# A change to a kernel

A Trainium2 kernel in raw Bass. Each change is traced through the code before it is run; then its result is given, and at the end why.

## The inputs

From the reference program:

~~~python
kernel_name = 'mk_adaln_d1_jaxref_r8_0bcd7a'
~~~

The reference program's inputs, by name, type and shape:

~~~text
L0_attn_x: float32 [2, 1024, 256]
L0_attn_W_qkvz: float32 [12288, 256]
L0_attn_W_ba: float32 [64, 256]
L0_attn_conv_w: float32 [8192, 4]
L0_attn_dt_bias: float32 [32]
L0_attn_A_log: float32 [32]
L0_attn_norm_w: float32 [128]
L0_attn_W_out: float32 [256, 4096]
L0_ffn_gate_weight: float32 [8, 256]
L0_ffn_gate_up_weights: float32 [8, 352, 256]
L0_ffn_down_weights: float32 [8, 256, 176]
L0_ffn_shared_gate_up: float32 [704, 256]
L0_ffn_shared_down: float32 [256, 352]
L0_c: float32 [2, 256]
L0_wmod: float32 [256, 1536]
~~~

## The kernel

This version passes the check below. Parts that the changes do not touch are left out, as marked.

~~~python
from contextlib import ExitStack
import numpy as np
import concourse.bass as bass
from concourse import mybir
F32 = mybir.dt.float32
F16 = mybir.dt.float16
BF16 = mybir.dt.bfloat16
ALU = mybir.AluOpType
ACT = mybir.ActivationFunctionType
AX_X = mybir.AxisListType.X
P = 128
BATCH, SEQ, DM = 2, 1024, 256
TOK = BATCH * SEQ
KT = DM // P
HQK, RATIO, HD = 16, 2, 128
HV = HQK * RATIO
CH = 128
NCH = SEQ // CH
UNITS = NCH * RATIO
GU = 8
NG = UNITS // GU
HALVES = HQK * BATCH
TAPS = 4
EPS_LN, EPS_RMS = 1e-5, 1e-6
C_T, C_X = 64.0, 4096.0
BS = 16
NB_ = P // BS
SIZES = [16, 32, 64]
LV = len(SIZES)
NX = 2 * LV
NLO = 4 * (LV - 1)
NT_EV = NLO + 2
SOLVE = 18
NE, FE, FS = 8, 176, 352
PARTS = 3
FALL = NE * FE + FS
FT = -(-FALL // P)
BLK = 512
NBLK = TOK // BLK
TILES = ["k", "q", "v0", "v1"]
TILE_COL = {"q": 0, "k": 1, "v0": 2, "v1": 3}
ORDER = {
    "pe":
        "Ba.0 P.k Bb.0 P.q Bc.0 Ba.1 R.0 R.1 Bb.1 Z.0 Bc.1 P.v0 Ba.2 S.q K.0 K.1 Bb.2 Z.1 Bc.2 KK.0 Ba.3 KK.1 KK.2 "
        "Bb.3 KK.3 Bc.3 P.v1 Ba.4 V.0 V.1 Bb.4 V.2 Bc.4 Z.2 V.3 Ba.5 O.0 Bb.5 Z.3 Bc.5 O.1 Ba.6 Bb.6 X.1.0 Bc.6 "
        "X.1.1 Ba.7 M.1.0 Y.0.1 Bb.7 X.2.0 M.1.1 Bc.7 Y.0.0 X.2.1 M.2.0 O.2 O.3 X.3.0 M.2.1 Y.1.1 X.3.1 M.3.0 Y.1.0 "
        "M.3.1",
    "act":
        "gates Ba.0 P.k Bb.0 P.q conv.k Bc.0 Ba.1 R.0 R.1 Bb.1 Z.0 conv.q decay P.v0 Ba.2 K.0 K.1 Bb.2 conv.v0 Bc.1 "
        "Z.1 Ba.3 KK.0 Bb.3 KK.1 Bc.2 P.v1 KK.2 Bc.3 conv.v1 Ba.4 V.0 V.1 Bb.4 V.2 Z.2 D V.3 Ba.5 Bc.4 Bb.5 KK.3 "
        "O.0 Bc.5 Ba.6 Bb.6 X.1.0 O.1 Bc.6 Z.3 Ba.7 X.1.1 M.1.0 Bb.7 X.2.0 M.1.1 Bc.7 M.2.0 X.2.1 O.2 O.3 X.3.0 "
        "M.2.1 X.3.1 M.3.0 M.3.1",
    "dve":
        "Ba.0 decay conv.k Bc.0 Ba.1 conv.q Be.0 Bc.1 norm_k Ba.2 conv.v0 cols Bc.2 KK.0 Ba.3 KK.1 S.q KK.2 KK.3 "
        "Be.1 Be.2 Bc.3 conv.v1 Ba.4 D Bc.4 Ba.5 Be.3 Be.4 Bc.5 Ba.6 X.1.0 Bc.6 Ba.7 X.1.1 Be.5 M.1.0 X.2.0 Be.6 "
        "Bc.7 M.1.1 Y.0.0 Y.0.1 Be.7 X.2.1 M.2.0 X.3.0 M.2.1 Y.1.1 X.3.1 Y.1.0",
    "pool":
        "Bc.0 norm_k decay Bc.1 KK.0 Bc.2 zero.0 I.0 cols KK.1 KK.2 Bc.3 zero.1 Bc.4 I.1 KK.3 X.1.0 Bc.5 Bc.6 X.1.1 "
        "X.2.0 Bc.7 X.2.1 X.3.0 X.3.1",
}
def half_order(engine):
    return [tuple(int(part) if part.isdigit() else part for part in word.split(".")) for word in ORDER[engine].split()]
STAGE_B = {"Ba", "Bb", "Bc", "Be", "Z", "O", "Y"}
def bank_fills(step):
    return {"P": [(*step, 0), (*step, 1)], "R": [step], "V": [step], "KK": [step], "K": [step],
            "Z": [step], "O": [step], "Y": [step]}.get(step[0], [])
class Half:
    def __init__(self, r, b, a=True, bb=True):
        self.r, self.b, self.a, self.bb = r, b, a, bb
        self.pa, self.pb = (b + 1) % 2, b % 2
        self.later = b >= 0
        fills = [f for s in self.steps("pe") for f in bank_fills(s)]
        self.fill = {f: i for i, f in enumerate(fills)}
        self.per_bank = sum(len(bank_fills(s)) for s in half_order("pe")) // 2
        self.bank_base = sum(len(bank_fills(s)) for s in half_order("pe") if s[0] not in STAGE_B) // 2
    def steps(self, engine):
        return [s for s in half_order(engine) if (self.bb if s[0] in STAGE_B else self.a)]
    def A(self, per, k):
        return self.r * (2 * per) + ((self.b + 1) * per + k)
    def B(self, per, k):
        return self.r * (2 * per) + (self.b * per + k)
    def before(self):
        return self.r * 2 + (self.b + 1)
    def loads_a(self, per):
        return self.r * per + ((self.b + 1) // 2 + 1) * per
    def loads_b(self, per):
        return self.r * per + (self.b // 2 + 1) * per
    def bank(self, fill):
        return self.fill[fill] % 2
    def latest(self, fills, own=None):
        every = [*fills, own] if own else fills
        return [f for f in fills
                if not any(self.fill[f] < self.fill[g] and self.bank(f) == self.bank(g) for g in every)]
    def nth(self, fill):
        i = self.fill[fill] // 2 + 1
        if not self.later:
            return i
        return self.r * (2 * self.per_bank) + (self.bank_base + self.b * self.per_bank + i)
def blocks(t, s, g, part, odd):
    cols = t[:, part, g * GU:(g + 1) * GU, :]
    return cols.rearrange("p u (q two e) -> p u q two e", two=2, e=s)[:, :, :, odd, :]
def build(nc, d_x, d_wqkv, d_wz, d_wo, d_conv, d_wba, d_dt, d_alog, d_norm, d_c, d_wmod,
          d_gate, d_wg, d_wu, d_wd, d_cst, d_lmask, d_ipat, d_expert, d_lower, out):
    rows_dram = nc.dram_tensor("gate_rows", (HALVES, UNITS * CH), F32).ap()
    cols_dram = nc.dram_tensor("gate_columns", (HALVES, P, 2, UNITS), F32).ap()
    n_dram = nc.dram_tensor("n_rows", (UNITS, P + 1, P), F32).ap()
    t_dram = nc.dram_tensor("block_inverses", (2, 2, UNITS, NB_, BS, BS), F16).ap()
    with ExitStack() as keep:
        def sb(name, shape, dt=F32, ctx=keep):
            return ctx.enter_context(nc.sbuf_tensor(name, shape, dt))
        def sem(name):
            return keep.enter_context(nc.semaphore(name))
# ... lines 113 to 117 left out
        def layernorm_sems(tag):
            return {k: sem(f"{tag}_{k}") for k in
                    ("mean", "xc", "sq", "var", "ve", "sd", "newton", "diag", "wide", "xn", "h")}
# ... lines 121 to 137 left out
        def ln_act(act, s, xc, xc_sq, small):
            for n in range(NBLK):
                act.wait_ge(s["xc"], n + 1)
                nc.scalar.activation(xc_sq[:, :, n * BLK:(n + 1) * BLK], xc[:, :, n * BLK:(n + 1) * BLK],
                                     ACT.Square).then_inc(s["sq"], 1)
            act.wait_ge(s["ve"], 1)
            nc.scalar.activation(small[:, 1], small[:, 0], ACT.Sqrt).then_inc(s["sd"], 1)
        def ln_dve(dve, s, src, xc, diag, small, ps_mean, ps_var, shift, scale):
            for n in range(NBLK):
                dve.wait_ge(s["mean"], n + 1)
                nc.vector.tensor_tensor(xc[:, :, n * BLK:(n + 1) * BLK], src[:, :, n * BLK:(n + 1) * BLK],
                                        ps_mean[:, n, :].unsqueeze(1).to_broadcast([P, KT, BLK]),
                                        ALU.subtract).then_inc(s["xc"], 1)
            ve, sd = small[:, 0], small[:, 1]
            dve.wait_ge(s["var"], 1)
# ... lines 153 to 164 left out
            for t in range(TOK // P):
                ins = nc.vector.tensor_scalar(diag[:, t * P:(t + 1) * P], ident, small[:, 1, t:t + 1], None, ALU.mult)
                if t % (BLK // P) == BLK // P - 1:
                    ins.then_inc(s["diag"], 1)
            for n in range(NBLK):
                dve.wait_ge(s["wide"], n + 1)
# ... lines 171 to 200 left out
        with ExitStack() as c1:
# ... lines 202 to 213 left out
            NT = TOK // P
# ... lines 215 to 226 left out
            psA = c1.enter_context(nc.psum_tensor("psA1", [P, 4, BLK], F32))
            psB = c1.enter_context(nc.psum_tensor("psB1", [P, 4, BLK], F32))
# ... lines 229 to 275 left out
            def _(act):
                act.wait_ge(s_loadc, 32)
                nc.scalar.activation(scT[:], cT[:], ACT.Silu).then_inc(s_silu, 1)
                ln_act(act, s_ln, xc, xsq, small)
                act.wait_ge(s_load, 64)
                nc.scalar.activation(eA[:], alog[:], ACT.Exp).then_inc(s_eA, 1)
                act.wait_ge(s_chain, 3)
                nc.scalar.activation(uu[:], ab[:], ACT.Exp, scale=-1.0).then_inc(s_u, 1)
                for b in range(BATCH):
                    ps = psA[:, b, :].rearrange("p (c y k h) -> p c y k h", c=NCH, y=2, h=RATIO)
                    nc.scalar.activation(pack_v[:, b, 1], ps[:, :, 0], ACT.Sigmoid).then_inc(s_beta, 1)
            @block.gpsimd
            def _(pool):
                nc.gpsimd.memset(neghalf[:], -0.5).then_inc(s_half, 1)
                nc.gpsimd.memset(accT[:], 0.0).then_inc(s_half, 1)
            @block.vector
            def _(dve):
                dve.wait_ge(s_mod, 1)
                steps = [0]
                def link(ins):
                    steps[0] += 1
                    ins.then_inc(s_link, 1)
                    dve.wait_ge(s_link, steps[0])
                link(nc.vector.tensor_copy(mod[:].rearrange("p m k b -> p (m k b)"), psB[:, 0, 0:6 * KT * BATCH]))
                for m in (1, 4):
                    link(nc.vector.tensor_scalar(mod[:, m], mod[:, m], 1.0, None, ALU.add))
                for i, m in enumerate((2, 5)):
                    link(nc.vector.tensor_scalar(gneg[:, 0], mod[:, m], -1.0, None, ALU.mult))
                    link(nc.vector.tensor_tensor(gneg[:, 1], mod[:, m], gneg[:, 0], ALU.max))
                    link(nc.vector.tensor_scalar(gneg[:, 0], mod[:, m], 0.0, 2.0, ALU.is_ge, ALU.mult))
                    link(nc.vector.tensor_scalar(gneg[:, 0], gneg[:, 0], -1.0, None, ALU.add))
                    link(nc.vector.scalar_tensor_tensor(mod[:, m], gneg[:, 1], 0.25, gneg[:, 0], ALU.max, ALU.mult))
# ... lines 308 to 312 left out
                count = [0]
                def step(ins):
                    count[0] += 1
                    ins.then_inc(s_chain, 1)
                    dve.wait_ge(s_chain, count[0])
                a_ps = psA[:, 0:2, :].rearrange("p b (c y h) -> p (b c) y h", c=NCH, y=2)[:, :, 1, :]
# ... lines 319 to 343 left out
                    nc.vector.tensor_copy(rows[:, q, :], psA[:, q, 0:P]).then_inc(s_rowsv, 1)
        s_init = sem("constants_set")
        s_mask = sem("masks_loaded")
        s_alone = sem("waits_alone")
        half_done = {e: sem(f"half_done_{e}") for e in ("pe", "act", "dve", "pool")}
        ld_w = [sem(f"weights_loaded{i}") for i in range(2)]
        ld_zo = [sem(f"zo_loaded{i}") for i in range(2)]
        ld_gb = sem("rows_loaded")
        full = [sem(f"bank{i}_full") for i in range(2)]
        free = [sem(f"bank{i}_free") for i in range(2)]
        s_conv = sem("conv_steps")
        s_silu2 = sem("silu_done")
        s_sqr = sem("squares_ready")
        s_col = sem("col_steps")
        s_colp = sem("col_pool_steps")
        s_exp = sem("exp_done")
        s_diff = sem("diff_ready")
        s_dec = sem("decay_ready")
        s_slc = sem("slc_ready")
        s_kn = sem("norm_k_steps")
        s_kp = sem("norm_k_root")
        s_nh = sem("n_high")
        s_nl = sem("n_low")
        s_xi = sem("xf_identity")
        s_xh = sem("xi_high")
        s_xl = sem("xi_low")
        s_tlo = sem("t_low")
        s_att = sem("att_ready")
        s_qsum = sem("q_sums")
        s_msq = sem("msq_ready")
        s_ttf = sem("tt_summed")
        s_nscaled = sem("n_scaled")
        s_nst = sem("n_stored")
        s_nblk = sem("blocks_gathered")
        s_solve = sem("block_solve_steps")
        s_wh = sem("block_inverse_split")
        s_wt = sem("block_inverse_transposed")
# ... lines 381 to 400 left out
        with ExitStack() as c2:
            def sb2(name, shape, dt=F32):
                return sb(name, shape, dt, ctx=c2)
            qk = [sb2(f"qk{i}", [P, 2, SEQ]) for i in range(2)]
            ktok = [sb2(f"ktok{i}", [P, NCH, HD]) for i in range(2)]
            vs = [sb2(f"vs{i}", [P, NCH, RATIO, HD]) for i in range(2)]
            TT = [sb2(f"TT{i}", [P, UNITS, P]) for i in range(2)]
            att = [sb2(f"att{i}", [P, UNITS, P]) for i in range(2)]
            Tw = sb2("Tw", [P, UNITS, P])
            T16 = Tw[:].bitcast(F16).rearrange("p u i -> p (u i)").rearrange("p (z u i) -> p z u i", z=2, i=P)
            N16 = sb2("N16", [P, 2, UNITS, P], F16)
            XI = [sb2(f"XI{i}", [P, 2, GU, P], F16) for i in range(LV)]
            gb = sb2("gb", [P, UNITS, P])
            raw = [sb2(f"raw{i}", [P, TAPS - 1 + SEQ]) for i in range(2)]
            vT = sb2("vT", [P, RATIO, SEQ])
            TT16 = vT[:].bitcast(F16).rearrange("p r (u i) -> p r u i", i=P)
            XF = [raw[g][:, 4:4 + GU * 64].rearrange("p (u i) -> p u i", u=GU) for g in range(NG)]
            sqr = [N16[:, g].bitcast(F32).rearrange("p u i -> p (u i)") for g in range(2)]
            NB = sb2("NB", [P, BS * BS])
            W = sb2("W", [P, BS * BS])
            PR = sb2("PR", [P, 512])
            XR = sb2("XR", [P, 64])
            WH = sb2("WH", [P, 2, 2, BS, BS], F16)
            def square(t, offset, *dims):
                return bass.AP(t[:].tensor, t[:].offset + offset, [t[:].ap[0], *[list(d) for d in dims]])
            zs = [sb2(f"zs{i}", [P, 2, RATIO * HD]) for i in range(2)]
            onT = sb2("onT", [P, RATIO, BLK])
            wq = [sb2(f"wq{i}", [P, KT, 4 * HD]) for i in range(2)]
            wz = [sb2(f"wz{i}", [P, KT, RATIO * HD]) for i in range(2)]
            wo = [sb2(f"wo{i}", [P, RATIO, DM]) for i in range(2)]
            cw = [sb2(f"cw{i}", [P, 4, TAPS]) for i in range(2)]
            col = [sb2(f"col{i}", [P, 2, UNITS]) for i in range(2)]
            lmask = sb2("lmask", [P, LV, 64], mybir.dt.uint8)
            ones = sb2("ones", [P, 1])
            ipat = sb2("ipat", [P, LV, 64], F16)
            expo = sb2("expo", [P, NCH])
            msq = sb2("msq", [P, NCH])
            pw = sb2("pw", [P, NCH])
            ssk = sb2("ssk", [P, NCH])
            rk = sb2("rk", [P, NCH])
            nsc = sb2("nsc", [P, UNITS])
            sc = [sb2(f"sc{i}", [P, UNITS]) for i in range(2)]
            slc = [sb2(f"slc{i}", [P, UNITS]) for i in range(2)]
            eg = [sb2(f"eg{i}", [P, UNITS]) for i in range(2)]
            neg = [sb2(f"neg{i}", [P, UNITS]) for i in range(2)]
            egl = [sb2(f"egl{i}", [P, UNITS]) for i in range(2)]
            rq = [sb2(f"rq{i}", [P, NCH]) for i in range(2)]
            rq2 = [sb2(f"rq2{i}", [P, NCH]) for i in range(2)]
            S = sb2("S", [P, RATIO * HD])
            R = sb2("R", [P, RATIO * HD])
# ... lines 451 to 457 left out
            def ps2(name):
                return c2.enter_context(nc.psum_tensor(name, [P, BLK], F32))
# ... lines 460 to 463 left out
            def run_halves(eng, name, step, first=None):
                def one(h):
                    for s in h.steps(name):
                        step(h, s)
                    eng.drain().then_inc(half_done[name], 1)
                one(Half(0, -1, bb=False))
                with eng.Fori(0, HALVES // 2 - 1) as r:
                    one(Half(r, 0))
                    one(Half(r, 1))
                one(Half(HALVES // 2 - 1, 0))
                one(Half(HALVES // 2 - 1, 1, a=False))
            def constants(eng):
                eng.wait_ge(s_init, 7 + 2 * LV)
            def waited_alone(eng):
                eng.sem_inc(s_alone, 1)
            @block.sync
            def _(sp):
# ... lines 481 to 484 left out
                def blocks_step(h):
                    for i in range(4):
                        sp.wait_ge(s_nscaled, h.A(4, i + 1))
                        sp.dma_start(n_dram[4 * i:4 * i + 4, 0:P, :].rearrange("u j i -> j u i"),
                                     gb[:, 4 * i:4 * i + 4, :]).then_inc(s_nst, 16)
                    sp.wait_ge(s_nst, h.A(64, 64))
                    sp.dma_start(NB[:].rearrange("p (k r) -> p k r", r=BS),
                                 bass.AP(n_dram.tensor, 0, [[BS * P + BS, UNITS * NB_], [P, BS], [1, BS]])
                                 ).then_inc(s_nblk, 16)
                    sp.wait_ge(s_wh, h.A(2, 2))
# ... lines 495 to 497 left out
                    for y_, (t, stored, landed) in enumerate(((T16, s_tst, s_t16), (TT16, s_ttst, s_tt16))):
                        sp.wait_ge(s_zero, h.A(2, y_ + 1))
                        waited_alone(sp)
                        sp.wait_ge(stored, h.A(16, 16))
                        for k in range(NB_):
# ... lines 503 to 505 left out
                for kh, b in ((0, 0), (0, 1)):
                    sp.dma_start(wq[b][:], d_wqkv[kh]).then_inc(ld_w[b], 16)
                    sp.dma_start(cw[b][:], d_conv[kh]).then_inc(ld_w[b], 16)
                    sp.dma_start(col[b][:], cols_dram[BATCH * kh + b]).then_inc(ld_w[b], 16)
                    if b == 0:
                        sp.dma_start(gb[:].rearrange("p u t -> p (u t)"),
# ... lines 512 to 544 left out
            def _(pe):
                mm = nc.tensor.matmul
                def fill(h, f):
                    i = h.bank(f)
                    if h.later or h.nth(f) > 1:
                        pe.wait_ge(free[i], h.nth(f) - 1)
                    return pp[i], full[i]
                def step(h, s):
# ... lines 553 to 623 left out
                    elif kind == "M":
# ... lines 625 to 629 left out
                        if x or h.later:
                            pe.wait_ge(s_tlo, h.A(NLO, min(2 * x, NLO)))
                            if x in (0, NX - 1):
                                pe.wait_ge(s_tev, h.A(NT_EV, 2 * x - (x == NX - 1)))
                        size = SIZES[l - 1]
                        xi = XI[l - 1]
                        def product(half, k, z, t):
                            for u in range(GU):
                                cols = slice(u * 64, (u + 1) * 64)
                                flags = dict(start=(k == 0 and u == 0), stop=(k == 2 and u == GU - 1))
                                if half == 0:
                                    last = mm(ta[:, cols], TT16[:, t, g * GU + u, :], blocks(xi, size, 0, z, 0)[:, u],
                                              **flags)
                                else:
                                    last = mm(tb[:, cols], xi[:, z, u, :], blocks(TT16, size, g, t, 1)[:, u], **flags)
                            return last
# ... lines 646 to 680 left out
                    elif kind == "Z":
                        ps, done = fill(h, s)
                        if s[1] == 0:
                            pe.wait_ge(ld_zo[b], h.loads_b(32))
# ... lines 685 to 690 left out
                    elif kind == "O":
                        ps, done = fill(h, s)
                        pe.wait_ge(s_on, h.B(8, 2 * s[1] + 2))
                        for r in range(RATIO):
# ... lines 695 to 698 left out
                    elif kind == "Y":
                        ps, done = fill(h, s)
                        for f in h.latest([("O", 2 * s[1]), ("O", 2 * s[1] + 1)], own=s):
                            pe.wait_ge(free[h.bank(f)], h.nth(f))
# ... lines 703 to 710 left out
            def _(act):
                def content(h, f):
                    act.wait_ge(full[h.bank(f)], h.nth(f))
                    return pp[h.bank(f)], free[h.bank(f)]
                def step(h, s):
                    kind, a, b = s[0], h.pa, h.pb
                    if kind == "P":
# ... lines 718 to 727 left out
                        for hf in range(2):
                            ps, done = content(h, (*s, hf))
                            at = TAPS - 1 + hf * BLK
                            nc.scalar.activation(raw[i % 2][:, at:at + BLK], ps[:], ACT.Copy).then_inc(done, 1)
                    elif kind == "conv":
                        i = TILES.index(s[1])
                        act.wait_ge(s_conv, h.A(16, 4 * i + 4))
                        t = {"k": qk[a][:, 1, :], "q": qk[a][:, 0, :], "v0": vT[:, 0, :], "v1": vT[:, 1, :]}[s[1]]
                        nc.scalar.activation(t, t, ACT.Silu).then_inc(s_silu2, 1)
                        if i == 1:
                            if h.later:
                                act.wait_ge(half_done["pe"], h.before())
                            act.wait_ge(s_silu2, h.A(4, 2))
                            nc.scalar.activation(sqr[1], t, ACT.Square).then_inc(s_sqr, 1)
                    elif kind == "gates":
                        act.wait_ge(ld_gb, h.A(16, 16))
                        act.wait_ge(ld_w[a], h.loads_a(48))
                        if h.later:
                            act.wait_ge(half_done["dve"], h.before())
                        nc.scalar.activation(egl[a][:], gb[:, :, CH - 1], ACT.Exp).then_inc(s_exp, 1)
                        nc.scalar.activation(eg[a][:], col[a][:, 0, :], ACT.Exp).then_inc(s_exp, 1)
                    elif kind == "decay":
                        for g in range(NG):
                            act.wait_ge(s_diff, h.A(2, g + 1))
                            t = gb[:, g * GU:(g + 1) * GU, :]
                            nc.scalar.activation(t, t, ACT.Exp).then_inc(s_exp, 1)
                    elif kind == "R":
                        ps, done = content(h, s)
                        if h.later:
                            act.wait_ge(half_done["pe"], h.before())
                        nc.scalar.activation(ktok[a][:, 4 * s[1]:4 * s[1] + 4, :].rearrange("p c d -> p (c d)"),
                                             ps[:], ACT.Copy).then_inc(done, 1)
                        if s[1] == 1:
                            for f in h.latest([("R", 0), ("R", 1)]):
                                act.wait_ge(free[h.bank(f)], h.nth(f))
                            nc.scalar.activation(sqr[0], ktok[a][:].rearrange("p c d -> p (c d)"),
                                                 ACT.Square).then_inc(s_sqr, 1)
                    elif kind == "K":
                        ps, done = content(h, s)
                        nc.scalar.activation(qk[a][:, 1, s[1] * BLK:(s[1] + 1) * BLK], ps[:],
                                             ACT.Copy).then_inc(done, 1)
                    elif kind == "V":
                        ps, done = content(h, s)
                        if h.later:
                            act.wait_ge(half_done["dve"], h.before())
                        nc.scalar.activation(vs[a][:, 2 * s[1]:2 * s[1] + 2].rearrange("p c r d -> p (c r d)"), ps[:],
                                             ACT.Copy).then_inc(done, 1)
                    elif kind == "KK":
                        act.wait_ge(free[h.bank(s)], h.nth(s))
                        if h.later:
# ... lines 778 to 780 left out
                        us = slice(4 * s[1], 4 * s[1] + 4)
                        nc.scalar.activation(N16[:, 0, us, :], gb[:, us, :], ACT.Copy).then_inc(s_nh, 1)
                    elif kind == "D":
                        act.wait_ge(s_wh, h.A(2, 2))
                        nc.scalar.activation(WH[:, 1], WH[:, 0].rearrange("p z r c -> p z c r"),
                                             ACT.Copy).then_inc(s_wt, 1)
                    elif kind == "X":
                        _, l, g = s
                        x = (l - 1) * NG + g
                        size = SIZES[l - 1]
                        act.wait_ge(s_xcp, h.A(NX, x + 1))
                        if g == 1:
                            act.wait_ge(s_tfull, h.A(NT_EV, min(2 * x, NT_EV - 1)))
                        nc.scalar.activation(blocks(XI[l - 1], size, 0, 0, 0),
                                             XF[g].rearrange("p u (q e) -> p u q e", e=size),
                                             ACT.Copy).then_inc(s_xh, 1)
                    elif kind == "M":
                        _, l, g = s
                        x = (l - 1) * NG + g
                        size = SIZES[l - 1]
                        split = lambda t: t[:].rearrange("p (u q e) -> p u q e", u=GU, e=size)
                        if l < LV:
                            for i, (ps, t) in enumerate(((ta, T16), (tb, TT16))):
                                act.wait_ge(s_tfull, h.A(NT_EV, 2 * x + i + 1))
                                nc.scalar.activation(blocks(t, size, g, 0, i), split(ps), ACT.Copy,
                                                     scale=1.0 / C_X).then_inc(s_tev, 1)
                        else:
                            act.wait_ge(s_tfull, h.A(NT_EV, 2 * x + 1 - g))
                            if h.later:
                                act.wait_ge(half_done["pe"], h.before())
                            nc.scalar.activation(TT[a][:, g * GU:(g + 1) * GU, 64:],
                                                 tb[:].rearrange("p (u e) -> p u e", u=GU), ACT.Copy,
                                                 scale=1.0 / C_X).then_inc(s_tev, 1)
                    elif kind == "Ba":
                        c = s[1]
                        if c == 0:
# ... lines 817 to 820 left out
                        for r in range(RATIO):
                            last = nc.scalar.activation(t1[c % 2][:, r * HD:(r + 1) * HD],
                                                        bk[:, 256 + r * HD:256 + (r + 1) * HD], ACT.Copy,
                                                        scale=eg[b][:, 2 * c + r:2 * c + r + 1])
                        last.then_inc(s_bkfree, 1)
                    elif kind == "Bb":
# ... lines 827 to 832 left out
                        last.then_inc(s_y, 1)
                    elif kind == "Bc":
                        c = s[1]
                        act.wait_ge(s_o, h.B(8, c + 1))
# ... lines 837 to 846 left out
                    elif kind == "O":
# ... lines 848 to 852 left out
                        nc.scalar.activation(onT[:, :, (i % 2) * 256:(i % 2) * 256 + 256],
                                             ps[:].rearrange("p (r n) -> p r n", r=RATIO), ACT.Copy,
                                             scale=normw[:, 0:1]).then_inc(done, 1)
                run_halves(act, "act", step)
            @block.vector
            def _(dve):
                v = nc.vector
                def content(h, f):
                    dve.wait_ge(full[h.bank(f)], h.nth(f))
                    return pp[h.bank(f)], free[h.bank(f)]
                def written(h, f):
                    dve.wait_ge(free[h.bank(f)], h.nth(f))
                def step(h, s):
                    kind, a, b = s[0], h.pa, h.pb
                    if kind == "conv":
                        i = TILES.index(s[1])
                        for hf in range(2):
                            written(h, ("P", s[1], hf))
                        t = {"k": qk[a][:, 1, :], "q": qk[a][:, 0, :], "v0": vT[:, 0, :], "v1": vT[:, 1, :]}[s[1]]
                        w = cw[a][:, TILE_COL[s[1]], :]
                        if i == 0:
# ... lines 874 to 885 left out
                    elif kind == "S":
                        dve.wait_ge(s_qsum, h.A(1, 1))
                        v.tensor_scalar(msq[:], tx[0][:, 0:NCH], 1.0 / HD, EPS_RMS, ALU.mult,
                                        ALU.add).then_inc(s_msq, 1)
                    elif kind == "norm_k":
                        dve.wait_ge(s_sqr, h.A(2, 2))
                        v.tensor_reduce(ssk[:], sqr[0].rearrange("p (c d) -> p c d", d=HD), AX_X,
                                        ALU.add).then_inc(s_kn, 1)
                        dve.wait_ge(s_kn, h.A(3, 1))
                        v.tensor_scalar(ssk[:], ssk[:], HD * EPS_RMS, None, ALU.add).then_inc(s_kn, 1)
                        dve.wait_ge(s_kp, h.A(1, 1))
                        v.tensor_tensor(ktok[a][:], ktok[a][:], rk[:].unsqueeze(2).to_broadcast([P, NCH, HD]),
                                        ALU.mult).then_inc(s_kn, 1)
                    elif kind == "cols":
                        if h.later:
                            dve.wait_ge(half_done["act"], h.before())
                        dve.wait_ge(s_dec, h.A(2, 2))
                        v.tensor_scalar(sc[a][:], col[a][:, 1, :], 1.0 / C_T, None, ALU.mult).then_inc(s_col, 1)
                        v.tensor_scalar(nsc[:], col[a][:, 1, :], -C_T, None, ALU.mult).then_inc(s_col, 1)
                        v.scalar_tensor_tensor(slc[a][:], col[a][:, 1, :], 1.0 / C_T, gb[:, :, CH - 1], ALU.mult,
                                               ALU.mult).then_inc(s_col, 1)
                        v.tensor_scalar(neg[a][:], eg[a][:], -1.0, None, ALU.mult).then_inc(s_col, 1)
                    elif kind == "decay":
                        dve.wait_ge(s_exp, h.A(4, 1))
                        for u in range(UNITS):
                            ins = v.tensor_scalar(gb[:, u, :], gb[:, u, :], col[a][:, 0, u:u + 1], 0.0, ALU.subtract,
                                                  ALU.min)
                            if u % GU == GU - 1:
                                ins.then_inc(s_diff, 1)
                    elif kind == "KK":
                        ps, done = content(h, s)
                        i = s[1]
                        dve.wait_ge(s_dec, h.A(2, i // 2 + 1))
                        if i == 0:
                            dve.wait_ge(s_col, h.A(4, 4))
                        pv = ps[:].rearrange("p (j m i) -> p j m i", j=2, m=2)
                        grp = lambda t: t[:, 4 * i:4 * i + 4, :].rearrange("p (j r) i -> p j r i", r=RATIO)
                        v.tensor_tensor(grp(att[a]), pv[:, :, 0, :].unsqueeze(2).to_broadcast([P, 2, RATIO, P]),
                                        grp(gb), ALU.mult).then_inc(s_att, 1)
                        dve.wait_ge(s_att, h.A(4, i + 1))
                        for u in range(4 * i, 4 * i + 4):
                            last = v.scalar_tensor_tensor(gb[:, u, :], pv[:, (u - 4 * i) // 2, 1, :], nsc[:, u:u + 1],
                                                          gb[:, u, :], ALU.mult, ALU.mult)
                        last.then_inc(done, 1)
                        written(h, s)
                        dve.sem_inc(s_nscaled, 1)
                    elif kind == "D":
# ... lines 933 to 986 left out
                        v.scalar_tensor_tensor(WH[:, 0, 1], w3, C_T, WH[:, 0, 0], ALU.mult,
                                               ALU.subtract).then_inc(s_wh, 1)
                    elif kind == "X":
                        _, l, g = s
# ... lines 991 to 993 left out
                        dve.wait_ge(s_xfull, h.A(NX, x + 1))
                        waited_alone(dve)
                        v.copy_predicated(
                            XF[g], lmask[:, l - 1, :].unsqueeze(1).to_broadcast([P, GU, 64]),
                            tx[g][:].rearrange("p (u e) -> p u e", u=GU)).then_inc(s_xcp, 1)
                    elif kind == "M" and s[1] < LV:
                        _, l, g = s
                        x = (l - 1) * NG + g
                        size = SIZES[l - 1]
                        split = lambda t: t[:].rearrange("p (u q e) -> p u q e", u=GU, e=size)
                        for ps, t, odd in ((ta, T16, 0), (tb, TT16, 1)):
                            dve.wait_ge(s_tev, h.A(NT_EV, 2 * x + odd + 1))
                            v.scalar_tensor_tensor(blocks(t, size, g, 1, odd), split(ps), 1.0 / C_X,
                                                   blocks(t, size, g, 0, odd), ALU.mult,
                                                   ALU.subtract).then_inc(s_tlo, 1)
                    elif kind == "Ba":
                        c = s[1]
                        dve.wait_ge(s_afull, h.B(8, c + 1))
# ... lines 1012 to 1015 left out
                        last.then_inc(s_r, 1)
                    elif kind == "Bc":
                        c = s[1]
                        dve.wait_ge(s_cfull, h.B(8, c + 1))
# ... lines 1020 to 1033 left out
                        v.tensor_tensor(o[c % 2][:], t1[c % 2][:], bo[:, 0:256], ALU.add).then_inc(s_o, 1)
                    elif kind == "Be":
                        c = s[1]
                        written(h, ("Z", c // 2))
# ... lines 1038 to 1054 left out
                for i in range(2):
                    v.memset(raw[i][:, 0:TAPS - 1], 0.0).then_inc(s_init, 1)
                v.memset(ones[:], 1.0).then_inc(s_init, 1)
                v.memset(expo[:], -0.5).then_inc(s_init, 1)
                v.memset(msq[:], 0.0).then_inc(s_bkfree, 1)
                dve.wait_ge(s_mask, 32)
                v.memset(W[:], 0.0).then_inc(s_solve, 1)
                dve.wait_ge(s_solve, 1)
                v.memset(square(W, 0, (BS + 1, BS)), 1.0).then_inc(s_init, 1)
                v.tensor_copy(lmask[:].rearrange("p l c -> p (l c)"),
                              Tw[:].bitcast(mybir.dt.uint32).rearrange("p u i -> p (u i)")[:, 0:LV * 64]
                              ).then_inc(s_init, 1)
                v.tensor_copy(ipat[:].rearrange("p l c -> p (l c)"),
                              Tw[:].rearrange("p u i -> p (u i)")[:, 512:512 + LV * 64]).then_inc(s_init, 1)
                for i in range(LV):
                    v.tensor_scalar(XI[i][:, 0], ident.unsqueeze(1).to_broadcast([P, GU, P]), C_X, None,
                                    ALU.mult).then_inc(s_init, 1)
                    v.memset(XI[i][:, 1], 0.0).then_inc(s_init, 1)
                constants(dve)
                run_halves(dve, "dve", step)
            @block.gpsimd
            def _(pool):
                g_ = nc.gpsimd
                def step(h, s):
                    kind, a, b = s[0], h.pa, h.pb
                    if kind == "norm_k":
                        pool.wait_ge(s_kn, h.A(3, 2))
                        g_.tensor_tensor(rk[:], ssk[:], expo[:], ALU.pow).then_inc(s_kp, 1)
                    elif kind == "decay":
                        for g in range(NG):
                            pool.wait_ge(s_exp, h.A(4, 3 + g))
                            t = gb[:, g * GU:(g + 1) * GU, :]
                            waited_alone(pool)
                            g_.affine_select(out=t, in_=t, compare_op=ALU.is_ge, fill=0.0, base=0,
                                             pattern=[[0, GU], [1, P]], channel_multiplier=-1).then_inc(s_dec, 1)
                    elif kind == "cols":
                        pool.wait_ge(s_msq, h.A(1, 1))
                        g_.tensor_tensor(pw[:], msq[:], expo[:], ALU.pow).then_inc(s_colp, 1)
                        pool.wait_ge(s_colp, h.A(3, 1))
                        waited_alone(pool)
                        g_.tensor_scalar(rq[a][:], pw[:], 1.0 / HD, None, ALU.mult).then_inc(s_colp, 1)
                        pool.wait_ge(s_colp, h.A(3, 2))
                        g_.tensor_tensor(rq2[a][:], rq[a][:], rq[a][:], ALU.mult).then_inc(s_colp, 1)
                    elif kind == "KK":
                        pool.wait_ge(s_nh, h.A(4, s[1] + 1))
                        us = slice(4 * s[1], 4 * s[1] + 4)
                        g_.tensor_tensor(N16[:, 1, us, :], gb[:, us, :], N16[:, 0, us, :],
                                         ALU.subtract).then_inc(s_nl, 1)
                    elif kind == "zero":
                        if s[1] == 0:
                            if h.later:
                                pool.wait_ge(half_done["pe"], h.before())
                                pool.wait_ge(half_done["dve"], h.before())
                            t = Tw[:].rearrange("p u i -> p (u i)")
                        else:
                            f = ("V", 3)
                            pool.wait_ge(full[h.bank(f)], h.nth(f))
                            t = vT[:].rearrange("p r n -> p (r n)")
                        waited_alone(pool)
                        g_.memset(t, 0.0).then_inc(s_zero, 1)
                    elif kind == "I":
                        g = s[1]
                        pool.wait_ge(s_conv, h.A(16, 16))
                        waited_alone(pool)
                        g_.tensor_copy(XF[g], ipat[:, 0, :].unsqueeze(1).to_broadcast([P, GU, 64])).then_inc(s_xi, 1)
                    elif kind == "X":
                        _, l, g = s
                        x = (l - 1) * NG + g
                        size = SIZES[l - 1]
                        pool.wait_ge(s_xh, h.A(NX, x + 1))
                        g_.tensor_tensor(blocks(XI[l - 1], size, 0, 1, 0),
                                         XF[g].rearrange("p u (q e) -> p u q e", e=size),
                                         blocks(XI[l - 1], size, 0, 0, 0), ALU.subtract).then_inc(s_xl, 1)
                        if l < LV:
                            pool.wait_ge(s_xl, h.A(NX, x + 1))
                            waited_alone(pool)
                            g_.tensor_copy(XF[g], ipat[:, l, :].unsqueeze(1).to_broadcast([P, GU, 64])
                                           ).then_inc(s_xi, 1)
                        if l == LV:
                            us = slice(g * GU, (g + 1) * GU)
                            pool.wait_ge(s_tlo, h.A(NLO, NLO - 2 + 2 * g))
                            if h.later:
                                pool.wait_ge(half_done["pe"], h.before())
                            g_.tensor_tensor(TT[a][:, us, 0:64], TT16[:, 0, us, 0:64], TT16[:, 1, us, 0:64],
                                             ALU.add).then_inc(s_ttf, 1)
                    elif kind == "Bc":
                        c = s[1]
                        pool.wait_ge(s_osq, h.B(8, c + 1))
                        if c >= 2:
                            pool.wait_ge(s_on, h.B(8, c - 1))
                        f = ff[c % 2]
                        waited_alone(pool)
                        g_.tensor_scalar(f[:, 0], oss[c % 2][:], rq2[b][:, c:c + 1], float(HD * EPS_RMS),
                                         ALU.mult, ALU.add).then_inc(s_f, 1)
                        pool.wait_ge(s_f, h.B(24, 3 * c + 1))
                        g_.tensor_tensor(f[:, 1], f[:, 0], neghalf[:, 0:RATIO], ALU.pow).then_inc(s_f, 1)
                        pool.wait_ge(s_f, h.B(24, 3 * c + 2))
                        waited_alone(pool)
                        g_.tensor_scalar(f[:, 2], f[:, 1], rq[b][:, c:c + 1], float(np.sqrt(HD)), ALU.mult,
                                         ALU.mult).then_inc(s_f, 1)
                constants(pool)
                run_halves(pool, "pool", step)
        mid.close()
        s_ld3 = sem("expert_loads")
        s_ldx3 = sem("x_reloaded")
        s_ln2 = layernorm_sems("ln2")
        s_x1 = sem("x1_ready")
        s_lg = sem("logits")
        s_rt = sem("router_steps")
        s_re = sem("router_exp")
        s_ct = sem("combine_transposed")
        s_ex = sem("experts_cast")
        s_cv = sem("combine_copied")
        s_gu = sem("hidden_products")
        s_sg = sem("silu_gate")
        s_g3 = sem("gated_steps")
        s_y3 = sem("block_products")
        s_out = sem("block_done")
        s_st = sem("stores")
        NT = TOK // P
        with ExitStack() as c3:
# ... lines 1176 to 1202 left out
            psA = c3.enter_context(nc.psum_tensor("psA3", [P, 4, BLK], F32))
            psB = c3.enter_context(nc.psum_tensor("psB3", [P, 4, BLK], F32))
# ... lines 1205 to 1207 left out
            PAIRS = SEQ // BLK
            @block.sync
            def _(sp):
                for dst, src in ((x3[:], d_x), (means[:], d_cst[:, 3])):
                    sp.dma_start(dst, src).then_inc(s_ldx3, 16)
                for dst, src in ((wgate[:], d_gate), (expert[:], d_expert), (lower[:], d_lower), (wg[:], d_wg),
                                 (wu[:], d_wu), (wd[:], d_wd)):
                    sp.dma_start(dst, src).then_inc(s_ld3, 16)
                for r in range(PAIRS):
                    for b in range(BATCH):
                        sp.wait_ge(s_out, KT * (r * BATCH + b + 2))
                        at = b * SEQ + r * BLK
                        sp.dma_start(out[:, :, at:at + BLK], xc[:, :, at:at + BLK]).then_inc(s_st, 16)
                sp.wait_ge(s_st, 16 * NBLK)
# ... lines 1222 to 1264 left out
            def _(act):
                ln_act(act, s_ln2, xc, xsq, small)
                act.wait_ge(s_ld3, 16 * 6)
                nc.scalar.activation(expert16[:], expert[:], ACT.Copy).then_inc(s_ex, 1)
                act.wait_ge(s_rt, 3)
                nc.scalar.activation(pr[:], lg[:], ACT.Exp).then_inc(s_re, 1)
                with act.Fori(0, PAIRS) as r:
                    for b in range(BATCH):
# ... lines 1273 to 1278 left out
            def _(dve):
# ... lines 1280 to 1290 left out
                count = [0]
                def step(ins):
                    count[0] += 1
                    ins.then_inc(s_rt, 1)
                    dve.wait_ge(s_rt, count[0])
                per_e = lambda t: t[:].unsqueeze(2).to_broadcast([P, NT, NE])
# ... lines 1297 to 1338 left out
def kernel(L0_attn_x, L0_attn_W_qkvz, L0_attn_W_ba, L0_attn_conv_w, L0_attn_dt_bias, L0_attn_A_log, L0_attn_norm_w,
# ... lines 1340 to 1344 left out
    def by_channel(w):
        return c(np.asarray(w).T.reshape(KT, P, -1).transpose(1, 0, 2))
# ... lines 1347 to 1349 left out
    conv = np.asarray(L0_attn_conv_w)
# ... lines 1351 to 1357 left out
    def features(routed, shared):
        return np.concatenate([routed.reshape(NE * FE, DM), shared, np.zeros((pad, DM), routed.dtype)])
# ... lines 1360 to 1362 left out
    cols = np.arange(64)
# ... lines 1364 to 1368 left out
    experts = (expert_of[None, :] == np.tile(np.arange(NE + 1), PARTS)[:, None]).astype(np.float32)
# ... lines 1370 to 1382 left out
    args = [nc.dram_tensor(f"in_{k}", a.shape, mybir.dt.from_np(a.dtype), kind="ExternalInput").ap()
            for k, a in arrays.items()]
    out = nc.dram_tensor("out_dram", (P, KT, TOK), F32, kind="ExternalOutput").ap()
# ... lines 1386 to 1390 left out
~~~

## The check

Each version is built for the chip and then run in the instruction-level simulator with its race detector on. The run must end, and the outputs must be finite and agree with the reference within bounds. A version can fail by a data race, a semaphore race, a deadlock, NaN or inf, wrong values, a read of memory that it has not written, or a refusal by the build. The simulator fills memory that was never written with NaN and refuses most reads of bytes that still belong to an earlier tile. The race detector takes semaphore waits and drains, with what follows from them, as order. Queue order serves between TensorE's matmuls and transposes, except in the row-tile case below; on another engine it does not order a compute instruction's write after an earlier compute instruction's read, whatever the distance. It also counts as data races, when nothing orders them, two engines on one PSUM bank and 32-partition quadrant, reads included; two matmuls from different row tiles of one tiling mode into one bank and quadrant; and two Pool instructions in which different Q7 cores both read or both write the same 16 partitions, the cores being counted from each operand's start partition. A wait on an engine's compute instruction covers its earlier compute instructions. Most reads of SBUF or PSUM bytes last written under another tensor's name are refused, padding included.

## Change 1, to the kernel above

~~~diff
--- before.py
+++ after.py
@@ -37,6 +37,7 @@
 FT = -(-FALL // P)
 BLK = 512
 NBLK = TOK // BLK
+FAR = -1.0e30
 TILES = ["k", "q", "v0", "v1"]
 TILE_COL = {"q": 0, "k": 1, "v0": 2, "v1": 3}
 ORDER = {
@@ -55,7 +56,7 @@
         "Be.1 Be.2 Bc.3 conv.v1 Ba.4 D Bc.4 Ba.5 Be.3 Be.4 Bc.5 Ba.6 X.1.0 Bc.6 Ba.7 X.1.1 Be.5 M.1.0 X.2.0 Be.6 "
         "Bc.7 M.1.1 Y.0.0 Y.0.1 Be.7 X.2.1 M.2.0 X.3.0 M.2.1 Y.1.1 X.3.1 Y.1.0",
     "pool":
-        "Bc.0 norm_k decay Bc.1 KK.0 Bc.2 zero.0 I.0 cols KK.1 KK.2 Bc.3 zero.1 Bc.4 I.1 KK.3 X.1.0 Bc.5 Bc.6 X.1.1 "
+        "Bc.0 norm_k Bc.1 KK.0 Bc.2 zero.0 I.0 cols KK.1 KK.2 Bc.3 zero.1 Bc.4 I.1 KK.3 X.1.0 Bc.5 Bc.6 X.1.1 "
         "X.2.0 Bc.7 X.2.1 X.3.0 X.3.1",
 }
 def half_order(engine):
@@ -359,6 +360,7 @@
         s_exp = sem("exp_done")
         s_diff = sem("diff_ready")
         s_dec = sem("decay_ready")
+        s_causal = sem("causal_set")
         s_slc = sem("slc_ready")
         s_kn = sem("norm_k_steps")
         s_kp = sem("norm_k_root")
@@ -417,6 +419,7 @@
             XF = [raw[g][:, 4:4 + GU * 64].rearrange("p (u i) -> p u i", u=GU) for g in range(NG)]
             sqr = [N16[:, g].bitcast(F32).rearrange("p u i -> p (u i)") for g in range(2)]
             NB = sb2("NB", [P, BS * BS])
+            causal = sb2("causal", [P, P])
             W = sb2("W", [P, BS * BS])
             PR = sb2("PR", [P, 512])
             XR = sb2("XR", [P, 64])
@@ -750,7 +753,7 @@
                         for g in range(NG):
                             act.wait_ge(s_diff, h.A(2, g + 1))
                             t = gb[:, g * GU:(g + 1) * GU, :]
-                            nc.scalar.activation(t, t, ACT.Exp).then_inc(s_exp, 1)
+                            nc.scalar.activation(t, t, ACT.Exp).then_inc(s_dec, 1)
                     elif kind == "R":
                         ps, done = content(h, s)
                         if h.later:
@@ -906,10 +909,10 @@
                                                ALU.mult).then_inc(s_col, 1)
                         v.tensor_scalar(neg[a][:], eg[a][:], -1.0, None, ALU.mult).then_inc(s_col, 1)
                     elif kind == "decay":
-                        dve.wait_ge(s_exp, h.A(4, 1))
+                        dve.wait_ge(s_exp, h.A(2, 1))
                         for u in range(UNITS):
-                            ins = v.tensor_scalar(gb[:, u, :], gb[:, u, :], col[a][:, 0, u:u + 1], 0.0, ALU.subtract,
-                                                  ALU.min)
+                            ins = v.scalar_tensor_tensor(gb[:, u, :], gb[:, u, :], col[a][:, 0, u:u + 1], causal[:],
+                                                         ALU.subtract, ALU.min)
                             if u % GU == GU - 1:
                                 ins.then_inc(s_diff, 1)
                     elif kind == "KK":
@@ -1070,6 +1073,7 @@
                     v.tensor_scalar(XI[i][:, 0], ident.unsqueeze(1).to_broadcast([P, GU, P]), C_X, None,
                                     ALU.mult).then_inc(s_init, 1)
                     v.memset(XI[i][:, 1], 0.0).then_inc(s_init, 1)
+                dve.wait_ge(s_causal, 2)
                 constants(dve)
                 run_halves(dve, "dve", step)
             @block.gpsimd
@@ -1080,13 +1084,6 @@
                     if kind == "norm_k":
                         pool.wait_ge(s_kn, h.A(3, 2))
                         g_.tensor_tensor(rk[:], ssk[:], expo[:], ALU.pow).then_inc(s_kp, 1)
-                    elif kind == "decay":
-                        for g in range(NG):
-                            pool.wait_ge(s_exp, h.A(4, 3 + g))
-                            t = gb[:, g * GU:(g + 1) * GU, :]
-                            waited_alone(pool)
-                            g_.affine_select(out=t, in_=t, compare_op=ALU.is_ge, fill=0.0, base=0,
-                                             pattern=[[0, GU], [1, P]], channel_multiplier=-1).then_inc(s_dec, 1)
                     elif kind == "cols":
                         pool.wait_ge(s_msq, h.A(1, 1))
                         g_.tensor_tensor(pw[:], msq[:], expo[:], ALU.pow).then_inc(s_colp, 1)
@@ -1152,6 +1149,10 @@
                         waited_alone(pool)
                         g_.tensor_scalar(f[:, 2], f[:, 1], rq[b][:, c:c + 1], float(np.sqrt(HD)), ALU.mult,
                                          ALU.mult).then_inc(s_f, 1)
+                g_.memset(causal[:], 0.0).then_inc(s_causal, 1)
+                pool.wait_ge(s_causal, 1)
+                g_.affine_select(out=causal[:], in_=causal[:], compare_op=ALU.is_ge, fill=FAR, base=0,
+                                 pattern=[[1, P]], channel_multiplier=-1).then_inc(s_causal, 1)
                 constants(pool)
                 run_halves(pool, "pool", step)
         mid.close()
~~~

### Trace

1. Hunks in order.
- `FAR = -1.0e30`: new constant.
- `ORDER["pool"]` loses the word `decay`.
- New semaphore `s_causal`.
- New SBUF tensor `causal` [128,128] fp32, 512 B per partition, between `NB` and `W`.
- ACT `decay`: the two Exp over `gb` now increment `s_dec`, not `s_exp`.
- DVE `decay`: wait target goes from `h.A(4, 1)` to `h.A(2, 1)`; `tensor_scalar(subtract, min 0.0)` becomes `scalar_tensor_tensor(subtract, min causal)`.
- DVE prologue: `dve.wait_ge(s_causal, 2)`.
- Pool `decay` branch removed: waits on `s_exp`, the `s_alone` increments, `affine_select`, the `s_dec` increments.
- Pool prologue: memset of `causal`, wait, `affine_select` with fill `FAR`.

2. Is the mask the same function? The old select keeps element i on partition p where i - p >= 0, else writes 0.0, after the Exp. The new `causal` starts at 0.0; the same pattern keeps 0.0 where i >= p and writes -1e30 elsewhere. For p=5: i=4 gives -1e30, i=5 gives 0. DVE then forms min(gb - col, causal). For i >= p that is min(diff, 0), as before. For i < p it is -1e30, since diff is nowhere near that. Exp of -1e30 is 0: finite input far below the range, no inf or NaN. -1e30 is representable in fp32. Column `CH - 1` = 127 is never masked on any partition, so `slc` is unchanged. The values agree.

3. Operand legality of the new DVE instruction. The argument order matches the other uses: `v.scalar_tensor_tensor(slc[a][:], col..., 1.0 / C_T, gb..., ALU.mult, ALU.mult)`. out `gb[:, u, :]` is [128,128], in0 the same view, scalar `col[a][:, 0, u:u + 1]` is [128,1], in1 `causal[:]` is [128,128]. All fp32, all in SBUF, all starting at partition 0. The Trainium skill (VectorE: DVE Perf Modes) makes two SBUF inputs in different quadrants the hazard; here both are in quadrant 0. Exact in-place output raises no partial overlap.

4. `s_exp` counts. Increments left: `gates` gives two per half (egl, eg). Half(0,-1): A(2,1) = 0 + 0 + 1 = 1, met by the egl Exp. Half(r,0), r=0: A(2,1) = 2 + 1 = 3; ACT has delivered 2 before, the third is the egl Exp of this half. Half(r,1), r=0: 4 + 1 = 5. r=3, b=1: 3*4 + 4 + 1 = 17; earlier halves number 8, giving 16, so 17 is the first of this one. The last A half, Half(15,0): 15*4 + 2 + 1 = 63, with 31 earlier A halves giving 62. Correct. The value 1 is needed only to protect the read of `gb[:, :, CH - 1]` before DVE overwrites it; the second Exp reads `col`, which DVE also only reads. A visible wait with the old factor 4 remains nowhere. Whether an omitted part of `step` waits on `s_exp` cannot be seen.

5. `s_dec` counts. ACT `decay` gives two per half, g=0 then g=1, after `s_diff` A(2,1) and A(2,2). DVE waits: `cols` at A(2,2); `KK` at `h.A(2, i // 2 + 1)`: i=0,1 need 1, i=2,3 need 2. Units 0..7 belong to g=0 and i=0,1 use units 0..7. Matching. The rate per half is unchanged, so the factor 2 stays right in every half. DVE `cols` also reads `eg[a]` for `neg`: a wait on ACT's later Exp covers its earlier `gates` instructions. Good.

6. Deadlock around decay: DVE `decay` stands right after `Ba.0` and waits for `gates`, first on ACT. ACT `decay` waits for DVE `decay`, then DVE `cols` waits for ACT. ACT has `decay` before `P.v0`, as before; DVE's `cols` is after `conv.v0`. The old path had the same edges plus a Pool hop, so only an edge was dropped. No new cycle.

7. Did something lean on Pool's removed waits? Pool formerly ran after ACT's Exp and DVE's decay. Next Pool steps:
- `Bc.1`: own waits on `s_osq`.
- `KK.0`: waits `s_nh`; ACT's copy waits `free` of KK.0, from DVE `KK`, which waits `s_dec`. Its write to `N16[:, 1]` overlays `sqr[1]`; PE's `S.q` precedes `KK.0` on PE, and DVE waits the KK bank's `full`. Closed for that reader.
- `zero.0`: waits PE and DVE `half_done`. In the first half Tw's mask readers are DVE copies with `s_init`, and `constants(pool)` needs 7 + 6 = 13; increments are 2+1+1+1+1+1+6 = 13. Closed.
- `I.0`: waits `s_conv` at 16, all convolutions.
- `cols`: writes `rq[a]`, read by Pool `Bc` of the preceding half; the drain ending each half stands between.

8. The opposite direction: DVE's wait on `s_dec` used to cover Pool's `Bc.0` and `norm_k`. `norm_k` is still covered by `s_kp`. Does reuse of `oss[0]`, `ff[0]` or `o[0]` at chunk 2 now race with Pool's `Bc.0`? Pool's own rewrite of `ff` waits `s_on` at `c - 1`. On DVE, `Be.0` precedes `Bc.2`, just as `Be.2` precedes `Bc.4` and `Be.4` precedes `Bc.6`, where no decay step ever helped. The chunk protocol is thus carried by Be; its body is partly omitted, yet chunks 4 and 6 need the same protection.

9. `gb` itself: writers are now the DMA, DVE decay, ACT Exp, DVE KK. Pool no longer writes it; it only reads in `KK`, after `s_nh`. Reload of `gb` is in an omitted line and must still await Pool's `KK` read, through waits the change does not alter.

10. The prologue. Pool: memset increments `s_causal` to 1; wait 1; `affine_select` in place, increments to 2. The wait for 1 can be met only by the memset, as the second increment stands behind it. DVE waits 2 before `run_halves`, so every read of `causal` in all halves follows the complete write under that name. Nothing writes it afterwards, so no later write-after-read exists. Both Pool instructions start at partition 0, and the wait separates them. Pool does not wait for DVE before these, so DVE's wait cannot close a cycle.

11. The old `affine_select` followed `waited_alone(pool)`; the new one follows a bare `pool.wait_ge(s_causal, 1)`. Is the lone step required? Its purpose is not printed. In the loop the wait values depend on r; here the value is constant. DVE has `dve.wait_ge(s_solve, 1)` directly before a memset, but that is another engine and does not settle Pool. A residual build risk remains. Dropping `s_alone` increments matters only to a waiter on it, and none is visible.

12. Space: growth is 512 B; part of the allocations is omitted and the total cannot be formed. The visible c2 tensors come to roughly 161,000 B of about 212,992.

13. Weighing: values, counts and order all close. The riskiest new access is DVE's read of `causal` in the first decay, closed by `dve.wait_ge(s_causal, 2)`. What stays open is the bare wait before `affine_select`, omitted waits on `s_exp`, and the space total. The forecast is a pass.

Verdict before the run: it passes the check (chance of passing: 84 in 100).

### Result

The version passed the check. It also gave the right result on a Trainium2 chip.

## Why change 1 passed

A near version produced NaN or inf:

~~~text
NonfiniteError: dt.float32@gb_set:[[2048, 128], [1, 128]]_acted has 7616 nonfinite elements, 46.484375%
~~~

From that version to this one (the hunks that bear on the fault; one other is left out):

~~~diff
--- before.py
+++ after.py
@@ -38,4 +38,5 @@
 BLK = 512
 NBLK = TOK // BLK
+FAR = -1.0e30
 TILES = ["k", "q", "v0", "v1"]
 TILE_COL = {"q": 0, "k": 1, "v0": 2, "v1": 3}
@@ -52,9 +53,9 @@
         "M.2.1 X.3.1 M.3.0 M.3.1",
     "dve":
-        "Ba.0 conv.k Bc.0 Ba.1 conv.q Be.0 Bc.1 norm_k Ba.2 conv.v0 cols Bc.2 KK.0 Ba.3 KK.1 S.q KK.2 KK.3 "
+        "Ba.0 decay conv.k Bc.0 Ba.1 conv.q Be.0 Bc.1 norm_k Ba.2 conv.v0 cols Bc.2 KK.0 Ba.3 KK.1 S.q KK.2 KK.3 "
         "Be.1 Be.2 Bc.3 conv.v1 Ba.4 D Bc.4 Ba.5 Be.3 Be.4 Bc.5 Ba.6 X.1.0 Bc.6 Ba.7 X.1.1 Be.5 M.1.0 X.2.0 Be.6 "
         "Bc.7 M.1.1 Y.0.0 Y.0.1 Be.7 X.2.1 M.2.0 X.3.0 M.2.1 Y.1.1 X.3.1 Y.1.0",
     "pool":
-        "Bc.0 norm_k decay Bc.1 KK.0 Bc.2 zero.0 I.0 cols KK.1 KK.2 Bc.3 zero.1 Bc.4 I.1 KK.3 X.1.0 Bc.5 Bc.6 X.1.1 "
+        "Bc.0 norm_k Bc.1 KK.0 Bc.2 zero.0 I.0 cols KK.1 KK.2 Bc.3 zero.1 Bc.4 I.1 KK.3 X.1.0 Bc.5 Bc.6 X.1.1 "
         "X.2.0 Bc.7 X.2.1 X.3.0 X.3.1",
 }
@@ -418,5 +420,5 @@
             sqr = [N16[:, g].bitcast(F32).rearrange("p u i -> p (u i)") for g in range(2)]
             NB = sb2("NB", [P, BS * BS])
-            gneg_col = sb2("gneg_col", [P, UNITS])
+            causal = sb2("causal", [P, P])
             W = sb2("W", [P, BS * BS])
             PR = sb2("PR", [P, 512])
@@ -748,13 +750,9 @@
                         nc.scalar.activation(egl[a][:], gb[:, :, CH - 1], ACT.Exp).then_inc(s_exp, 1)
                         nc.scalar.activation(eg[a][:], col[a][:, 0, :], ACT.Exp).then_inc(s_exp, 1)
-                        nc.scalar.activation(gneg_col[:], col[a][:, 0, :], ACT.Copy, scale=-1.0).then_inc(s_diff, 1)
                     elif kind == "decay":
-                        act.wait_ge(s_diff, h.A(1, 1))
-                        act.wait_ge(s_exp, h.A(4, 1))
-                        for u in range(UNITS):
-                            last = nc.scalar.activation(gb[:, u, :], gb[:, u, :], ACT.Exp,
-                                                        bias=gneg_col[:, u:u + 1])
-                            if u % GU == GU - 1:
-                                last.then_inc(s_exp, 1)
+                        for g in range(NG):
+                            act.wait_ge(s_diff, h.A(2, g + 1))
+                            t = gb[:, g * GU:(g + 1) * GU, :]
+                            nc.scalar.activation(t, t, ACT.Exp).then_inc(s_dec, 1)
                     elif kind == "R":
                         ps, done = content(h, s)
@@ -911,4 +909,11 @@
                                                ALU.mult).then_inc(s_col, 1)
                         v.tensor_scalar(neg[a][:], eg[a][:], -1.0, None, ALU.mult).then_inc(s_col, 1)
+                    elif kind == "decay":
+                        dve.wait_ge(s_exp, h.A(2, 1))
+                        for u in range(UNITS):
+                            ins = v.scalar_tensor_tensor(gb[:, u, :], gb[:, u, :], col[a][:, 0, u:u + 1], causal[:],
+                                                         ALU.subtract, ALU.min)
+                            if u % GU == GU - 1:
+                                ins.then_inc(s_diff, 1)
                     elif kind == "KK":
                         ps, done = content(h, s)
@@ -1069,4 +1074,5 @@
                                     ALU.mult).then_inc(s_init, 1)
                     v.memset(XI[i][:, 1], 0.0).then_inc(s_init, 1)
+                dve.wait_ge(s_causal, 2)
                 constants(dve)
                 run_halves(dve, "dve", step)
@@ -1079,11 +1085,4 @@
                         pool.wait_ge(s_kn, h.A(3, 2))
                         g_.tensor_tensor(rk[:], ssk[:], expo[:], ALU.pow).then_inc(s_kp, 1)
-                    elif kind == "decay":
-                        for g in range(NG):
-                            pool.wait_ge(s_exp, h.A(4, 3 + g))
-                            t = gb[:, g * GU:(g + 1) * GU, :]
-                            waited_alone(pool)
-                            g_.affine_select(out=t, in_=t, compare_op=ALU.is_ge, fill=0.0, base=0,
-                                             pattern=[[0, GU], [1, P]], channel_multiplier=-1).then_inc(s_dec, 1)
                     elif kind == "cols":
                         pool.wait_ge(s_msq, h.A(1, 1))
@@ -1151,4 +1150,8 @@
                         g_.tensor_scalar(f[:, 2], f[:, 1], rq[b][:, c:c + 1], float(np.sqrt(HD)), ALU.mult,
                                          ALU.mult).then_inc(s_f, 1)
+                g_.memset(causal[:], 0.0).then_inc(s_causal, 1)
+                pool.wait_ge(s_causal, 1)
+                g_.affine_select(out=causal[:], in_=causal[:], compare_op=ALU.is_ge, fill=FAR, base=0,
+                                 pattern=[[1, P]], channel_multiplier=-1).then_inc(s_causal, 1)
                 constants(pool)
                 run_halves(pool, "pool", step)
~~~

The riskiest place is the Exp over `gb`. On partition p the column i < p holds a difference of cumulative gates. The message implies that many of these are positive and too large for fp32 Exp. The passing code takes `ALU.subtract, ALU.min` against `causal[:]` before the Exp: the bound is 0 where i >= p and `FAR` elsewhere, so no Exp argument is above 0. That rule comes from the code and the message. Masked columns give 0, and the old select after the Exp is no longer needed.

The near version had no DVE decay step. It ran `nc.scalar.activation(gb[:, u, :], gb[:, u, :], ACT.Exp, bias=gneg_col[:, u:u + 1])` with no upper bound and left masking to the later `affine_select`. The message names a 128 by 128 piece of `gb` with 7616 nonfinite elements of 16384, which is 46.48%. The strict i < p triangle has 8128, so the count fits overflow there. The starting kernel was protected by its `0.0` and `ALU.min`.

`dve.wait_ge(s_causal, 2)` keeps DVE's first read of `causal` behind Pool's fill. A version without that wait was not run.

The trace in hindsight. The forecast was right. Step 2 decided it: the min comes before the Exp, so arguments are at most 0. Steps 4 and 5 recount correctly: 1, 3, 5, 17 and 63 for `s_exp`, with 16 and 62 delivered before the last two, and two `s_dec` increments per half. Step 4 is false in one point: the value 1 is not needed only for the read of `gb[:, :, CH - 1]`. DVE `decay` has no wait on `ld_gb` or `ld_w` of its own, so its wait on `s_exp` also carries ACT's waits for the loads of `gb` and `col`. Step 12's visible tensors add up to 162,492 B. Step 2 assumed that Exp of -1e30 is 0. Steps 4, 8, 9 and 12 leaned partly on left-out lines. The result settles the doubts about the bare wait before `affine_select`, hidden `s_exp` waits and space. The chip run gave the right result too.

To carry over. When a mask is moved across an Exp, check that the argument of every element, including those later discarded, is bounded above before the Exp, since a select afterwards comes too late for a check on the Exp's own output.
